# A change to a kernel

A Trainium2 kernel in Tile for eight cores. Each change is traced through the code before it is run; then its result is given, and at the end why.

## The inputs

From the reference program:

~~~python
kernel_name = 'mk_xattn_ffn_d1_seqx_r4_647808'
~~~

The reference program's inputs, by name, type and shape, before any split over the cores:

~~~text
x: bfloat16 [64, 128, 256]
ctx_1024: bfloat16 [64, 128, 256]
L0_xattn_igate_w: bfloat16 [8, 768]
L0_xattn_igate_b: bfloat16 [8]
L0_xattn_fgate_w: bfloat16 [8, 768]
L0_xattn_fgate_b: bfloat16 [8]
L0_xattn_ln_scale: bfloat16 [256]
L0_ffn_w1: bfloat16 [1024, 256]
L0_ffn_conv_w: bfloat16 [1024, 1, 3]
L0_ffn_conv_b: bfloat16 [1024]
L0_ffn_w2: bfloat16 [256, 1024]
~~~

## The kernel

This version passes the check below.

~~~python
import math
import ml_dtypes
import numpy as np
from concourse import bass, mybir
from concourse.libnrt import PhysicalAddress
from concourse.replica_groups import get_dma_mask_from_physical, logical_to_physical_core_id
AX = ("core_a", "core_b", "hbm")
BF = mybir.dt.bfloat16
F32 = mybir.dt.float32
F16 = mybir.dt.float16
I16 = mybir.dt.int16
ALU = mybir.AluOpType
ACT = mybir.ActivationFunctionType
AXL = mybir.AxisListType
ET = mybir.EngineType
NB = 8
GB = 4
FB = 2
NP = NB // FB
NH = 8
DH = 32
D = 256
HID = 1024
MAGIC = 1536.0
def input_shard_spec():
    return {"x": (AX, None, None), "ctx_1024": (AX, None, None)}
def _merge(*gens):
    todo = []
    for order, chunks in enumerate(gens):
        for i, c in enumerate(chunks):
            todo.append(((i + 0.5) / len(chunks), order, c))
    for _, _, c in sorted(todo, key=lambda t: (t[0], t[1])):
        c()
def kernel(tc, ins, outs):
    nc = tc.nc
    V, S, G, T = nc.vector, nc.scalar, nc.gpsimd, nc.tensor
    x, ctx, out = ins["x"], ins["ctx_1024"], outs[0]
    bf = ml_dtypes.bfloat16
    r = np.arange(128)
    head = np.array([4 * (n % 2) + 2 * (n // 4) + (n // 2) % 2 for n in range(NH)])
    maskh = (r[:, None] % 8 == head[None, :]).astype(np.float32)
    negm = np.where(r[:, None] <= r[None, :], 0.0, -1e30)
    cls = (r // 8) % 4
    c_b = nc.inline_tensor(np.concatenate([np.eye(128), maskh, negm], 1).astype(bf))
    abc = np.stack([cls == 3, cls < 2, (cls == 2) * 1.0 - (cls == 3) * 1.0, cls == 1, (cls > 1) * -1.0, (cls == 0) * 1.0 - (cls == 1) * 1.0], 1)
    c_f = nc.inline_tensor(np.concatenate([np.eye(128), abc], 1).astype(np.float32))
    c_h = nc.inline_tensor(np.eye(128, dtype=np.float16))
    cpool = tc.tile_pool(name="const", bufs=1)
    wpool = tc.tile_pool(name="work", bufs=2)
    ppool = tc.tile_pool(name="psum", bufs=2, space=bass.MemoryType.PSUM)
    dpool = tc.tile_pool(name="dram", bufs=1, space=bass.MemoryType.DRAM)
    with cpool as cp, wpool as wp, ppool as pp, dpool as dp:
        def aux(shape, dt, name):
            return pp.tile(shape, dt, name=name, tag="aux", bufs=2)
        cbt = cp.tile([128, 264], BF, name="cbt")
        cft = cp.tile([128, 134], F32, name="cft")
        idh = cp.tile([128, 128], F16, name="idh")
        idb, mskh, neg = cbt[:, 0:128], cbt[:, 128:136], cbt[:, 136:264]
        idf = cft[:, 0:128]
        alp, bet, gam, alp2, bet2, gam2 = (cft[:, 128 + i:129 + i] for i in range(6))
        xs = [cp.tile([128, FB, D], BF, name=f"xs{g}") for g in range(NP)]
        cx = [cp.tile([128, FB, D], BF, name=f"cx{g}") for g in range(NP)]
        xr = x[:, :, :].rearrange("b p d -> p b d")
        cr = ctx[:, :, :].rearrange("b p d -> p b d")
        wgr = cp.tile([64, 768], BF, name="wgr")
        gbr = cp.tile([128, 2], BF, name="gbr")
        w1s = cp.tile([128, 8, D], BF, name="w1s")
        w2s = cp.tile([128, 2, HID], BF, name="w2s")
        cbb = cp.tile([128, 8], BF, name="cbb")
        lnb = cp.tile([128, D], BF, name="lnb")
        cwd = dp.tile([3, HID], BF, name="cwd")
        cwb = cp.tile([128, 3, HID], BF, name="cwb")
        ld = nc.sync.dma_start
        def load_pair(g):
            ld(out=xs[g][:], in_=xr[:, g * FB:(g + 1) * FB])
            ld(out=cx[g][:], in_=cr[:, g * FB:(g + 1) * FB])
        load_pair(0)
        ld(out=cbt[:], in_=c_b[:, :])
        for i, nm in enumerate(("igate", "fgate")):
            src = ins[f"L0_xattn_{nm}_w"][:, :].unsqueeze(0).to_broadcast([4, 8, 768])
            ld(out=wgr[32 * i:32 * i + 32, :], in_=src)
        load_pair(1)
        for i, nm in enumerate(("igate", "fgate")):
            src = ins[f"L0_xattn_{nm}_b"][:].rearrange("(o n u) -> o n u", o=1, u=1).to_broadcast([16, 8, 1])
            ld(out=gbr[:, i:i + 1], in_=src)
        ld(out=cft[:], in_=c_f[:, :])
        ld(out=w1s[:], in_=ins["L0_ffn_w1"][:, :].rearrange("(m p) d -> p m d", p=128))
        ld(out=cwd[:], in_=ins["L0_ffn_conv_w"][:, :, :].rearrange("h o j -> (o j) h"))
        ld(out=idh[:], in_=c_h[:, :])
        load_pair(2)
        load_pair(3)
        ld(out=lnb[:], in_=ins["L0_xattn_ln_scale"][:].rearrange("(o n) -> o n", o=1).to_broadcast([128, D]))
        ld(out=cwb[:].rearrange("p j h -> p (j h)"), in_=cwd[:].rearrange("j h -> (j h)").rearrange("(o n) -> o n", o=1).to_broadcast([128, 3 * HID]))
        ld(out=cbb[:], in_=ins["L0_ffn_conv_b"][:].rearrange("(m p) -> p m", p=128))
        ld(out=w2s[:], in_=ins["L0_ffn_w2"][:, :].rearrange("(m p) d -> p m d", p=128))
        S.preload_act_table_set("natural_log_exp_and_others")
        ones = cp.tile([128, 128], BF, name="ones")
        G.memset(ones[:], 1.0)
        onesf = cp.tile([128, 128], F32, name="onesf")
        G.memset(onesf[:], 1.0)
        mhalf = cp.tile([128, 2], F32, name="mhalf")
        G.memset(mhalf[:], -0.5)
        lnc = cp.tile([128, 1], F32, name="lnc")
        G.memset(lnc[:], 0.5 * math.log(DH))
        mag = cp.tile([128, 1], F32, name="mag")
        G.memset(mag[:], -MAGIC)
        vaug = [cp.tile([128, FB, NH, DH + 1], BF, name=f"vaug{g}") for g in range(NP)]
        for t in vaug:
            G.memset(t[:, :, :, DH:DH + 1], 1.0)
        xqTs = [cp.tile([128, 2, FB, 130], BF, name=f"xqT{g}") for g in range(2)]
        for t in xqTs:
            G.memset(t[:, :, :, 0:1], 0.0)
            G.memset(t[:, :, :, 129:130], 0.0)
        cbf = cp.tile([128, 8], F32, name="cbf")
        wg = cp.tile([128, 6, 64], BF, name="wg")
        gbf = cp.tile([128, 2], F32, name="gbf")
        def gate_weights():
            pw = aux([128, 6, 64], BF, "pw")
            for k in range(6):
                T.transpose(pw[:, k], wgr[:, k * 128:(k + 1) * 128], idb[0:64, 0:64])
            S.copy(wg[:], pw[:])
            V.tensor_copy(gbf[:], gbr[:])
        qT = [cp.tile([128, FB, 2, 128], BF, name=f"qT{g}") for g in range(NP)]
        kT = [cp.tile([128, FB, 2, 128], BF, name=f"kT{g}") for g in range(NP)]
        lnq = {}
        def ln1(g):
            h = {}
            def ctxt():
                pt = pp.tile([128, FB, 2, 128], BF, name="pt", tag="mm")
                for f in range(FB):
                    for k in range(2):
                        T.transpose(pt[:, f, k], cx[g][:, f, k * 128:(k + 1) * 128], idb)
                S.copy(kT[g][:], pt[:])
            def stats():
                mv = wp.tile([128, FB, 2], F32, name="mv1")
                for f in range(FB):
                    st = wp.tile([128, 6], F32, name="st1")
                    V.bn_stats(st[:], xs[g][:, f])
                    V.bn_aggr(mv[:, f], st[:])
                rs = wp.tile([128, FB], F32, name="rs1")
                V.tensor_scalar(rs[:], mv[:, :, 1], 1e-5, None, op0=ALU.add)
                G.tensor_tensor(rs[:], rs[:], mhalf[:], op=ALU.pow)
                h["mv"], h["rs"] = mv, rs
            def apply():
                q = wp.tile([128, FB, D], BF, name="q")
                for f in range(FB):
                    V.tensor_scalar(q[:, f], xs[g][:, f], h["mv"][:, f, 0:1], h["rs"][:, f:f + 1], op0=ALU.subtract, op1=ALU.mult)
                pt = pp.tile([128, FB, 2, 128], BF, name="pt", tag="mm")
                for f in range(FB):
                    for k in range(2):
                        T.transpose(pt[:, f, k], q[:, f, k * 128:(k + 1) * 128], idb)
                S.copy(qT[g][:], pt[:])
            def va():
                G.tensor_copy(vaug[g][:, :, :, 0:DH], cx[g][:].rearrange("p f (h e) -> p f h e", h=NH))
            return [ctxt, stats, apply, va]
        Dm = [cp.tile([128, 2, 2, FB, 256], BF, name=f"Dm{g}") for g in range(NP)]
        en = [cp.tile([128, GB, NH], F32, name=f"en{g}") for g in range(2)]
        def gates(g):
            h = {}
            def c0():
                pz = aux([128, 2, 128], F32, "pz")
                for ty in (1, 0):
                    for k in range(6):
                        for bb in range(GB):
                            T.matmul(pz[32 * bb:32 * bb + 32, ty], lhsT=wg[:, k, 32 * ty:32 * ty + 32], rhs=(qT if k < 2 else kT)[g * 2 + bb // FB][:, bb % FB, k % 2], start=(k == 0), stop=(k == 5))
                ab = wp.tile([128, 128], F32, name="ab")
                S.activation(ab[:], pz[:, 1], ACT.Abs, bias=gbf[:, 1:2])
                S.activation(ab[:], ab[:], ACT.Exp, scale=-1.0)
                S.activation(ab[:], ab[:], ACT.Ln, bias=1.0)
                z0 = wp.tile([128, 128], F32, name="z0")
                V.tensor_scalar(z0[:], pz[:, 1], gbf[:, 1:2], 0.0, op0=ALU.add, op1=ALU.min)
                h.update(pz=pz, ab=ab, z0=z0)
            def c0b():
                pz, ab, z0 = h["pz"], h["ab"], h["z0"]
                cs = wp.tile([128, 128], F32, name="cs")
                V.tensor_tensor_scan(cs[:], z0[:], ab[:], 0.0, op0=ALU.add, op1=ALU.subtract)
                a = wp.tile([128, 128], F32, name="a")
                V.scalar_tensor_tensor(a[:], pz[:, 0], gbf[:, 0:1], cs[:], op0=ALU.add, op1=ALU.subtract)
                h.update(cs=cs, a=a)
            def c1():
                cs, a = h["cs"], h["a"]
                Mt = wp.tile([128, 128], F32, name="Mt")
                V.tensor_tensor_scan(Mt[:], a[:], a[:], -3.0e38, op0=ALU.max, op1=ALU.max)
                at = wp.tile([128, 128], F32, name="at")
                S.activation(at[:], a[:], ACT.Identity, scale=alp2, bias=bet2)
                mt = wp.tile([128, 128], F32, name="mt")
                S.activation(mt[:], Mt[:], ACT.Identity, scale=alp, bias=bet)
                Mh = wp.tile([128, 128], BF, name="Mh")
                V.tensor_copy(Mh[:], Mt[:])
                ah = wp.tile([128, 128], BF, name="ah")
                V.tensor_copy(ah[:], a[:])
                Rb = wp.tile([128, 1, 128], BF, name="Rb")
                V.scalar_tensor_tensor(Rb[:, 0], Mh[:], gam, mt[:], op0=ALU.mult, op1=ALU.add)
                Rms = []
                for hf in range(2):
                    Rm = wp.tile([128, NH // 2, 128], BF, name=f"Rm{hf}")
                    eng = V if hf == 0 else G
                    eng.tensor_tensor(Rm[:], Rb[:].to_broadcast([128, 4, 128]), mskh[:, 4 * hf:4 * hf + 4].unsqueeze(2).to_broadcast([128, 4, 128]), op=ALU.mult)
                    Rms.append(Rm)
                Lb = wp.tile([128, 128], BF, name="Lb")
                V.scalar_tensor_tensor(Lb[:], ah[:], gam2, at[:], op0=ALU.mult, op1=ALU.add)
                V.tensor_tensor(cs[:], cs[:], Mt[:], op=ALU.add)
                h.update(Rm=Rms, Lb=Lb)
            def c3():
                pm = aux([128, GB, NH], F32, "pm")
                T.matmul(pm[:], lhsT=h["cs"][:], rhs=idf.rearrange("p (b c h) -> p b c h", b=GB, c=4)[:, :, 0], start=True, stop=True)
                S.activation(en[g][:], pm[:], ACT.Exp, scale=-1.0, bias=lnc[:])
            def dm(u, hf):
                def run():
                    pd = pp.tile([128, 2, 512], F32, name="pd", tag="qk")
                    for f in range(FB):
                        T.matmul(pd[:, f], lhsT=idb, rhs=neg.unsqueeze(1).to_broadcast([128, 4, 128]), start=True, stop=False)
                    for f in range(FB):
                        p0 = 32 * (2 * u + f)
                        T.matmul(pd[:, f], lhsT=h["Lb"][p0:p0 + 32], rhs=h["Rm"][hf][p0:p0 + 32], start=False, stop=True)
                    S.activation(Dm[g * 2 + u][:, hf].rearrange("p i f s -> p f i s"), pd[:].rearrange("p f (i s) -> p f i s", i=2), ACT.Exp)
                return run
            return [c0, c0b, c1, dm(0, 0), dm(0, 1), c3, dm(1, 0), dm(1, 1)]
        mw, wts = {}, {}
        W1 = cp.tile([128, 2, 3, HID], BF, name="W1")
        W2 = cp.tile([128, 8, D], BF, name="W2")
        def wmean(nm, w):
            def run():
                junk = wp.tile([128, 2048], BF, name="junk", bufs=1)
                sa = cp.tile([128, 1], F32, name=f"sa{nm}")
                S.activation(junk[:], w[:].rearrange("p m d -> p (m d)"), ACT.Abs, accum_out=sa[:])
                mw[nm] = sa
            return run
        def wscale(nm):
            def run():
                sa = mw[nm]
                ps = aux([128, 1], F32, "ps")
                T.matmul(ps[:], lhsT=onesf[:], rhs=sa[:], start=True, stop=True)
                m_ = cp.tile([128, 1], F32, name=f"mw{nm}")
                V.tensor_scalar(m_[:], ps[:], 1.0 / (HID * D), 1e-5, op0=ALU.mult, op1=ALU.max)
                mr = cp.tile([128, 1], F32, name=f"mr{nm}")
                V.reciprocal(mr[:], m_[:])
                mw[nm] = (m_, mr)
            return run
        def wtern(nm, w):
            def run():
                wt = cp.tile([128, 2048], F16, name=f"wt{nm}")
                V.tensor_scalar(wt[:], w[:].rearrange("p m d -> p (m d)"), mw[nm][1][:], MAGIC, op0=ALU.mult, op1=ALU.add)
                V.tensor_scalar(wt[:], wt[:], MAGIC - 1.0, MAGIC + 1.0, op0=ALU.max, op1=ALU.min)
                wts[nm] = wt
            return run
        w1T = cp.tile([128, 2, HID], BF, name="w1T")
        def w1trans(k):
            def run():
                wt = wts["1"][:].rearrange("p (m d) -> p m d", m=8)
                pt = pp.tile([128, 8, 128], F16, name="ptw", tag="mm")
                for m in range(8):
                    T.transpose(pt[:, m], wt[:, m, k * 128:(k + 1) * 128], idh[:])
                V.tensor_scalar(w1T[:, k], pt[:].rearrange("p m h -> p (m h)"), -MAGIC, None, op0=ALU.add)
            return run
        def w1fold(k, j):
            def run():
                eng = V if j < 2 else G
                eng.tensor_tensor(W1[:, k, j], w1T[:, k], cwb[:, j], op=ALU.mult)
            return run
        def w2trans(half):
            def run():
                wt = wts["2"][:].rearrange("p (m d) -> p m d", m=2)
                pt = pp.tile([128, 4, 2, 128], F16, name="ptv", tag="mm")
                for kk in range(4):
                    k = half * 4 + kk
                    for m in range(2):
                        T.transpose(pt[:, kk, m], wt[:, m, k * 128:(k + 1) * 128], idh[:])
                S.activation(W2[:, half * 4:(half + 1) * 4], pt[:].rearrange("p k m d -> p k (m d)"), ACT.Identity, bias=mag[:])
            return run
        ys = [cp.tile([128, FB, D], BF, name=f"ys{g}") for g in range(NP)]
        x2s, mxs = {}, {}
        def attn(g):
            h = {}
            def qkm(hf):
                def run():
                    pq = pp.tile([128, 2, FB, 2, 128], F32, name="pq", tag="qk")
                    for f in range(FB):
                        for j in range(2):
                            for i2 in range(2):
                                p0 = 32 * (2 * hf + i2)
                                T.matmul(pq[:, i2, f, j], lhsT=kT[g][p0:p0 + 32, f, j], rhs=qT[g][p0:p0 + 32, f, j], start=True, stop=True)
                    h[hf] = pq
                return run
            def cm(hf):
                def run():
                    if hf == 0:
                        h["C"] = wp.tile([128, 2, 2, FB, 256], BF, name="C")
                    V.tensor_tensor(h["C"][:, hf].rearrange("p i f s -> p i (f s)"), h[hf][:].rearrange("p i f j s -> p i (f j s)"), Dm[g][:, hf].rearrange("p i f s -> p i (f s)"), op=ALU.mult)
                return run
            def num(f):
                def run():
                    if f == 0:
                        h["hS"] = wp.tile([128, FB, NH, DH], F32, name="hS")
                        h["sh"] = wp.tile([128, 2, FB], F32, name="sh")
                    b = g * FB + f
                    hS, sh = h["hS"], h["sh"]
                    pn = aux([128, NH, DH + 1], F32, "pn")
                    for n in range(NH):
                        i, j = n % 4, n // 4
                        T.matmul(pn[:, n], lhsT=h["C"][:, i // 2, i % 2, f, j * 128:(j + 1) * 128], rhs=vaug[g][:, f, n], start=True, stop=True)
                    den = wp.tile([128, NH, 1], F32, name="den")
                    V.scalar_tensor_tensor(den[:, :, 0], pn[:, :, DH], -1.0, en[b // GB][:, b % GB], op0=ALU.mult, op1=ALU.max)
                    V.tensor_tensor(den[:, :, 0], pn[:, :, DH], den[:, :, 0], op=ALU.max)
                    V.tensor_scalar(den[:, :, 0], den[:, :, 0], 1e-6 * math.sqrt(DH), None, op0=ALU.add)
                    V.reciprocal(den[:], den[:])
                    junk = wp.tile([128, D], BF, name="junk2")
                    V.tensor_tensor_reduce(hS[:, f], pn[:, :, 0:DH], den[:].to_broadcast([128, NH, DH]), 1.0, 0.0, ALU.mult, ALU.add, sh[:, 0, f:f + 1])
                    S.activation(junk[:], hS[:, f].rearrange("p h e -> p (h e)"), ACT.Square, accum_out=sh[:, 1, f:f + 1])
                return run
            def stat():
                h["r"], h["nmr"] = moments(h["sh"], True)
            def apply():
                t = wp.tile([128, FB, D], F32, name="t1")
                for f in range(FB):
                    S.activation(t[:, f], h["hS"][:, f].rearrange("p h e -> p (h e)"), ACT.Identity, scale=h["r"][:, f:f + 1], bias=h["nmr"][:, f:f + 1])
                    G.tensor_tensor(t[:, f], t[:, f], lnb[:], op=ALU.mult)
                h["t"] = t
            def resid():
                x2 = wp.tile([128, FB, D], F32, name="x2", bufs=4)
                mx = wp.tile([128, 4, FB], F32, name="mx")
                junk = wp.tile([128, D], BF, name="junk2")
                for f in range(FB):
                    V.tensor_tensor_reduce(x2[:, f], h["t"][:, f], xs[g][:, f], 1.0, -3.0e38, ALU.add, ALU.max, mx[:, 0, f:f + 1])
                    S.activation(junk[:], x2[:, f], ACT.Copy, accum_out=mx[:, 2, f:f + 1])
                    S.activation(junk[:], x2[:, f], ACT.Square, accum_out=mx[:, 3, f:f + 1])
                x2s[g], mxs[g] = x2, mx
            return [qkm(0), cm(0), qkm(1), cm(1), num(0), num(1), stat, apply, resid]
        def moments(s, full):
            nm = wp.tile([128, FB], F32, name="nm_")
            v = wp.tile([128, FB], F32, name="v_")
            q = wp.tile([128, FB], F32, name="q_")
            V.tensor_scalar(nm[:], s[:, 0], -1.0 / D, 0.0, op0=ALU.mult, op1=ALU.add)
            V.tensor_scalar(v[:], s[:, 1], 1.0 / D, 1e-5, op0=ALU.mult, op1=ALU.add)
            V.tensor_tensor(q[:], nm[:], nm[:], op=ALU.mult)
            V.tensor_tensor(v[:], v[:], q[:], op=ALU.subtract)
            rr = wp.tile([128, FB], F32, name="r_")
            G.tensor_tensor(rr[:], v[:], mhalf[:], op=ALU.pow)
            if full:
                V.tensor_tensor(nm[:], nm[:], rr[:], op=ALU.mult)
            return rr, nm
        def quant(g):
            h = {}
            def c0():
                V.tensor_reduce(mxs[g][:, 1], x2s[g][:], axis=AXL.X, op=ALU.min)
                h["r"], h["nm"] = moments(mxs[g][:, 2:4], False)
            def c1():
                mx, rr, nm = mxs[g], h["r"], h["nm"]
                d = wp.tile([128, 4, FB], F32, name="d_")
                V.tensor_tensor(d[:, 0], mx[:, 0], nm[:], op=ALU.add)
                V.scalar_tensor_tensor(d[:, 1], mx[:, 1], -1.0, nm[:], op0=ALU.mult, op1=ALU.subtract)
                V.tensor_tensor(d[:, 0], d[:, 0], d[:, 1], op=ALU.max)
                V.tensor_tensor(d[:, 0], d[:, 0], rr[:], op=ALU.mult)
                V.tensor_scalar(d[:, 0], d[:, 0], 1e-5, 1.0 / 127.0, op0=ALU.max, op1=ALU.mult)
                V.reciprocal(d[:, 1], d[:, 0])
                V.tensor_tensor(d[:, 1], d[:, 1], rr[:], op=ALU.mult)
                V.tensor_tensor(d[:, 2], nm[:], d[:, 1], op=ALU.mult)
                V.tensor_scalar(d[:, 2], d[:, 2], MAGIC, None, op0=ALU.add)
                V.tensor_scalar(d[:, 3], d[:, 0], mw["1"][0][:], None, op0=ALU.mult)
                h["d"] = d
            def c2():
                d = h["d"]
                ch = wp.tile([128, FB, D], F16, name="ch")
                xq = wp.tile([128, FB, D], BF, name="xq")
                for f in range(FB):
                    V.tensor_scalar(ch[:, f], x2s[g][:, f], d[:, 1, f:f + 1], d[:, 2, f:f + 1], op0=ALU.mult, op1=ALU.add)
                    G.tensor_scalar(xq[:, f], ch[:, f], -MAGIC, d[:, 3, f:f + 1], op0=ALU.add, op1=ALU.mult)
                h["xq"] = xq
            def c3():
                pt = aux([128, 2, FB, 128], BF, "ptq")
                for f in range(FB):
                    for k in range(2):
                        T.transpose(pt[:, k, f], h["xq"][:, f, k * 128:(k + 1) * 128], idb)
                S.copy(xqTs[g % 2][:, :, :, 1:129], pt[:])
            return [c0, c1, c2, c3]
        hss = {}
        def ffn1(g):
            def tile(m):
                def run():
                    if m == 0:
                        hss[g] = wp.tile([128, 8, FB * 128], BF, name="hs")
                    ph = pp.tile([128, FB * 128], F32, name="ph", tag="mm")
                    i = 0
                    for j in range(3):
                        for k in range(2):
                            T.matmul(ph[:], lhsT=W1[:, k, j, m * 128:(m + 1) * 128], rhs=xqTs[g % 2][:, k, :, j:j + 128], start=(i == 0), stop=(i == 5))
                            i += 1
                    S.activation(hss[g][:, m], ph[:], ACT.Silu, bias=cbf[:, m:m + 1])
                return run
            return [tile(m) for m in range(8)]
        def ffn2(g):
            h = {}
            def c0():
                hs = hss[g]
                ha = wp.tile([128, 8, FB * 128], I16, name="ha", bufs=1)
                V.tensor_scalar(ha[:], hs[:].bitcast(I16), 0x7FFF, None, op0=ALU.bitwise_and)
                h["hb"] = ha[:].bitcast(BF)
            def c1():
                hb = h["hb"]
                f1 = wp.tile([128, 4, FB * 128], BF, name="f1", bufs=1)
                V.tensor_tensor(f1[:], hb[:, 0:4], hb[:, 4:8], op=ALU.max)
                V.tensor_tensor(f1[:, 0:2], f1[:, 0:2], f1[:, 2:4], op=ALU.max)
                f3 = wp.tile([128, FB, 128], BF, name="f3")
                V.tensor_tensor(f3[:].rearrange("p f t -> p (f t)"), f1[:, 0], f1[:, 1], op=ALU.max)
                pf = aux([128, FB, 128], BF, "pf")
                for f in range(FB):
                    T.transpose(pf[:, f], f3[:, f], idb)
                h["pf"] = pf
            def c2():
                am = wp.tile([128, FB], F32, name="am2")
                V.tensor_reduce(am[:], h["pf"][:], axis=AXL.X, op=ALU.max)
                V.tensor_scalar(am[:], am[:], 1e-5, 1.0 / 127.0, op0=ALU.max, op1=ALU.mult)
                sb = wp.tile([128, FB, 1], BF, name="sb")
                with nc.allow_low_precision(reason="bf16 quantisation scale, the same one dequantises"):
                    V.reciprocal(sb[:, :, 0], am[:])
                dg = wp.tile([128, FB, 128], BF, name="dg")
                G.tensor_tensor(dg[:], idb.unsqueeze(1).to_broadcast([128, FB, 128]), sb[:].to_broadcast([128, FB, 128]), op=ALU.mult)
                iv = wp.tile([128, FB], F32, name="iv")
                V.reciprocal(iv[:], sb[:, :, 0])
                V.tensor_scalar(iv[:], iv[:], mw["2"][0][:], None, op0=ALU.mult)
                pb = aux([128, FB * 128], F32, "pb")
                T.matmul(pb[:], lhsT=ones[:], rhs=dg[:].rearrange("p f t -> p (f t)"), start=True, stop=True)
                sbc = wp.tile([128, 1, FB * 128], BF, name="sbc")
                S.copy(sbc[:, 0], pb[:])
                h.update(iv=iv, sbc=sbc)
            def c3():
                hi = wp.tile([128, 8, FB * 128], I16, name="hi", bufs=1)
                hq = wp.tile([128, 8, FB * 128], BF, name="hq")
                for u in range(2):
                    sl = slice(4 * u, 4 * u + 4)
                    V.tensor_tensor(hi[:, sl], hss[g][:, sl], h["sbc"][:].to_broadcast([128, 4, FB * 128]), op=ALU.mult)
                    if u == 0:
                        G.tensor_copy(hq[:, sl], hi[:, sl])
                    else:
                        S.copy(hq[:, sl], hi[:, sl])
                h["hq"] = hq
            def mm2(f):
                def run():
                    py = aux([128, D], F32, "py")
                    for k in range(8):
                        kk = (k + 4) % 8
                        T.matmul(py[:], lhsT=h["hq"][:, kk, f * 128:(f + 1) * 128], rhs=W2[:, kk], start=(k == 0), stop=(k == 7))
                    yt = wp.tile([128, D], F32, name="yt")
                    S.activation(yt[:], py[:], ACT.Copy, scale=h["iv"][:, f:f + 1])
                    G.tensor_tensor(ys[g][:, f], yt[:], x2s[g][:, f], op=ALU.add)
                    if f == FB - 1:
                        nc.sync.dma_start(out=out[g * FB:(g + 1) * FB].rearrange("b p d -> p b d"), in_=ys[g][:])
                return run
            return [c0, c1, c2, c3, mm2(0), mm2(1)]
        every = [cp.tile([128, 8, FB, D], BF, name=f"every{g}") for g in range(NP)]
        with tc.collective(replica_groups=[list(range(8))], shared_outs=[e[:] for e in every], sems=NP) as cc:
            def gather(g):
                def run():
                    for arm in tc.SwitchCoreId([ET.Pool, ET.SP], n=128):
                        rank = arm.logical % 8
                        root = logical_to_physical_core_id(arm.logical - rank, arm.node_id_4)
                        if rank == 0:
                            if g == 0:
                                cc.wait_entry_barrier(synchronizes=[e[:] for e in every])
                            n = sum(bin(get_dma_mask_from_physical(logical_to_physical_core_id(arm.logical + s, arm.node_id_4), root)).count("1") for s in range(1, 8))
                            cc.wait_inc(cc.sems[g], n, acquire=[every[g][:]])
                            for s in range(1, 8):
                                b0 = s * NB + g * FB
                                nc.sync.dma_start(out=out[b0:b0 + FB].rearrange("b p d -> p b d"), in_=every[g][:, s])
                        else:
                            pa = PhysicalAddress.from_phys(root, node_id=arm.node_id_4)
                            mask = get_dma_mask_from_physical(arm.pa.phys, root)
                            cc.remote_dma(every[g][:, rank], ys[g][:], remote_sem=cc.sems[g], pid=pa.pnc, routing_id=pa.rid, dma_engine_mask=mask)
                return run
            L, G0, A0, Q0 = [ln1(g) for g in range(NP)], gates(0), attn(0), quant(0)
            G1 = gates(1)
            with tc.manual_schedule():
                gate_weights()
                for c in (L[0][0], L[0][1], L[1][0], L[1][1], L[0][2], L[1][2], L[0][3], L[1][3]):
                    c()
                G0[0]()
                wmean("1", w1s)()
                G0[1]()
                G0[2]()
                wscale("1")()
                G0[3]()
                wtern("1", w1s)()
                G0[4]()
                G0[5]()
                A0[0]()
                A0[2]()
                w1trans(0)()
                A0[1]()
                A0[3]()
                A0[4]()
                w1trans(1)()
                A0[5]()
                G0[6]()
                L[2][0]()
                A0[6]()
                w1fold(0, 0)()
                w1fold(1, 0)()
                A0[7]()
                L[2][1]()
                G0[7]()
                A0[8]()
                L[3][0]()
                w1fold(0, 1)()
                Q0[0]()
                w1fold(1, 1)()
                L[2][2]()
                Q0[1]()
                L[3][1]()
                Q0[2]()
                L[3][2]()
                Q0[3]()
                w1fold(0, 2)()
                w1fold(1, 2)()
                L[2][3]()
                L[3][3]()
                V.tensor_copy(cbf[:], cbb[:])
                for c in G1:
                    c()
                wmean("2", w2s)()
                wscale("2")()
                wtern("2", w2s)()
            _merge([w2trans(0), w2trans(1)], attn(1))
            _merge(ffn1(0), quant(1), attn(2))
            _merge(ffn1(1), ffn2(0) + [gather(0)], quant(2), attn(3))
            _merge(ffn1(2), ffn2(1) + [gather(1)], quant(3))
            _merge(ffn1(3), ffn2(2) + [gather(2)])
            _merge(ffn2(3) + [gather(3)])
~~~

## The check

Each version is built for the chip and then run in the instruction-level simulator with its race detector on. The run must end, and the outputs must be finite and agree with the reference within bounds. A version can fail by a data race, a semaphore race, a deadlock, NaN or inf, wrong values, a read of memory that it has not written, or a refusal by the build. The simulator fills memory that was never written with NaN and refuses most reads of bytes that still belong to an earlier tile. Tile gives a tile its slot at its first write; tiles of one tag take their slots in the order in which the code first writes them, while other ready work may be reordered; a deadlock over slots is found when the kernel is built. The race detector takes semaphore waits and drains, with what follows from them, as order. Queue order serves between TensorE's matmuls and transposes, except in the row-tile case below; on another engine it does not order a compute instruction's write after an earlier compute instruction's read, whatever the distance. It also counts as data races, when nothing orders them, two engines on one PSUM bank and 32-partition quadrant, reads included; two matmuls from different row tiles of one tiling mode into one bank and quadrant; and two Pool instructions in which different Q7 cores both read or both write the same 16 partitions, the cores being counted from each operand's start partition. A wait on an engine's compute instruction covers its earlier compute instructions. Most reads of SBUF or PSUM bytes last written under another tensor's name are refused, padding included.

## Change 1, to the kernel above

~~~diff
--- before.py
+++ after.py
@@ -41,10 +41,11 @@
     maskh = (r[:, None] % 8 == head[None, :]).astype(np.float32)
     negm = np.where(r[:, None] <= r[None, :], 0.0, -1e30)
     cls = (r // 8) % 4
-    c_b = nc.inline_tensor(np.concatenate([np.eye(128), maskh, negm], 1).astype(bf))
-    abc = np.stack([cls == 3, cls < 2, (cls == 2) * 1.0 - (cls == 3) * 1.0, cls == 1, (cls > 1) * -1.0, (cls == 0) * 1.0 - (cls == 1) * 1.0], 1)
-    c_f = nc.inline_tensor(np.concatenate([np.eye(128), abc], 1).astype(np.float32))
-    c_h = nc.inline_tensor(np.eye(128, dtype=np.float16))
+    sel = np.stack([cls == 3, cls < 2, (cls == 2) * 1.0 - (cls == 3) * 1.0, cls == 1, (cls > 1) * -1.0, (cls == 0) * 1.0 - (cls == 1) * 1.0], 1)
+    c_all = nc.inline_tensor(np.concatenate([
+        np.concatenate([np.eye(128), maskh, negm], 1).astype(bf),
+        np.concatenate([np.eye(128), sel], 1).astype(np.float32).view(bf),
+        np.eye(128).astype(np.float16).view(bf)], 1))
     cpool = tc.tile_pool(name="const", bufs=1)
     wpool = tc.tile_pool(name="work", bufs=2)
     ppool = tc.tile_pool(name="psum", bufs=2, space=bass.MemoryType.PSUM)
@@ -52,14 +53,16 @@
     with cpool as cp, wpool as wp, ppool as pp, dpool as dp:
         def aux(shape, dt, name):
             return pp.tile(shape, dt, name=name, tag="aux", bufs=2)
-        cbt = cp.tile([128, 264], BF, name="cbt")
-        cft = cp.tile([128, 134], F32, name="cft")
-        idh = cp.tile([128, 128], F16, name="idh")
-        idb, mskh, neg = cbt[:, 0:128], cbt[:, 128:136], cbt[:, 136:264]
+        cst = cp.tile([128, 660], BF, name="cst")
+        idb, mskh, neg = cst[:, 0:128], cst[:, 128:136], cst[:, 136:264]
+        cft = cst[:, 264:532].bitcast(F32)
+        idh = cst[:, 532:660].bitcast(F16)
         idf = cft[:, 0:128]
         alp, bet, gam, alp2, bet2, gam2 = (cft[:, 128 + i:129 + i] for i in range(6))
-        xs = [cp.tile([128, FB, D], BF, name=f"xs{g}") for g in range(NP)]
-        cx = [cp.tile([128, FB, D], BF, name=f"cx{g}") for g in range(NP)]
+        xa = [cp.tile([128, n, D], BF, name=f"xa{i}") for i, n in enumerate((FB, FB, 2 * FB))]
+        ca = [cp.tile([128, n, D], BF, name=f"ca{i}") for i, n in enumerate((FB, FB, 2 * FB))]
+        xs = [xa[0][:], xa[1][:], xa[2][:, 0:FB], xa[2][:, FB:2 * FB]]
+        cx = [ca[0][:], ca[1][:], ca[2][:, 0:FB], ca[2][:, FB:2 * FB]]
         xr = x[:, :, :].rearrange("b p d -> p b d")
         cr = ctx[:, :, :].rearrange("b p d -> p b d")
         wgr = cp.tile([64, 768], BF, name="wgr")
@@ -71,24 +74,21 @@
         cwd = dp.tile([3, HID], BF, name="cwd")
         cwb = cp.tile([128, 3, HID], BF, name="cwb")
         ld = nc.sync.dma_start
-        def load_pair(g):
-            ld(out=xs[g][:], in_=xr[:, g * FB:(g + 1) * FB])
-            ld(out=cx[g][:], in_=cr[:, g * FB:(g + 1) * FB])
-        load_pair(0)
-        ld(out=cbt[:], in_=c_b[:, :])
+        def load(i, lo, hi):
+            ld(out=xa[i][:], in_=xr[:, lo:hi])
+            ld(out=ca[i][:], in_=cr[:, lo:hi])
+        load(0, 0, FB)
+        ld(out=cst[:], in_=c_all[:, :])
         for i, nm in enumerate(("igate", "fgate")):
             src = ins[f"L0_xattn_{nm}_w"][:, :].unsqueeze(0).to_broadcast([4, 8, 768])
             ld(out=wgr[32 * i:32 * i + 32, :], in_=src)
-        load_pair(1)
+        load(1, FB, 2 * FB)
         for i, nm in enumerate(("igate", "fgate")):
             src = ins[f"L0_xattn_{nm}_b"][:].rearrange("(o n u) -> o n u", o=1, u=1).to_broadcast([16, 8, 1])
             ld(out=gbr[:, i:i + 1], in_=src)
-        ld(out=cft[:], in_=c_f[:, :])
         ld(out=w1s[:], in_=ins["L0_ffn_w1"][:, :].rearrange("(m p) d -> p m d", p=128))
         ld(out=cwd[:], in_=ins["L0_ffn_conv_w"][:, :, :].rearrange("h o j -> (o j) h"))
-        ld(out=idh[:], in_=c_h[:, :])
-        load_pair(2)
-        load_pair(3)
+        load(2, 2 * FB, 4 * FB)
         ld(out=lnb[:], in_=ins["L0_xattn_ln_scale"][:].rearrange("(o n) -> o n", o=1).to_broadcast([128, D]))
         ld(out=cwb[:].rearrange("p j h -> p (j h)"), in_=cwd[:].rearrange("j h -> (j h)").rearrange("(o n) -> o n", o=1).to_broadcast([128, 3 * HID]))
         ld(out=cbb[:], in_=ins["L0_ffn_conv_b"][:].rearrange("(m p) -> p m", p=128))
@@ -119,7 +119,6 @@
             for k in range(6):
                 T.transpose(pw[:, k], wgr[:, k * 128:(k + 1) * 128], idb[0:64, 0:64])
             S.copy(wg[:], pw[:])
-            V.tensor_copy(gbf[:], gbr[:])
         qT = [cp.tile([128, FB, 2, 128], BF, name=f"qT{g}") for g in range(NP)]
         kT = [cp.tile([128, FB, 2, 128], BF, name=f"kT{g}") for g in range(NP)]
         lnq = {}
@@ -151,13 +150,15 @@
                         T.transpose(pt[:, f, k], q[:, f, k * 128:(k + 1) * 128], idb)
                 S.copy(qT[g][:], pt[:])
             def va():
-                G.tensor_copy(vaug[g][:, :, :, 0:DH], cx[g][:].rearrange("p f (h e) -> p f h e", h=NH))
+                G.tensor_copy(vaug[g][:, :, :, 0:DH], cx[g].rearrange("p f (h e) -> p f h e", h=NH))
             return [ctxt, stats, apply, va]
         Dm = [cp.tile([128, 2, 2, FB, 256], BF, name=f"Dm{g}") for g in range(NP)]
         en = [cp.tile([128, GB, NH], F32, name=f"en{g}") for g in range(2)]
         def gates(g):
             h = {}
             def c0():
+                if g == 0:
+                    V.tensor_copy(gbf[:], gbr[:])
                 pz = aux([128, 2, 128], F32, "pz")
                 for ty in (1, 0):
                     for k in range(6):
@@ -250,12 +251,12 @@
                 wt = wts["1"][:].rearrange("p (m d) -> p m d", m=8)
                 pt = pp.tile([128, 8, 128], F16, name="ptw", tag="mm")
                 for m in range(8):
-                    T.transpose(pt[:, m], wt[:, m, k * 128:(k + 1) * 128], idh[:])
-                V.tensor_scalar(w1T[:, k], pt[:].rearrange("p m h -> p (m h)"), -MAGIC, None, op0=ALU.add)
+                    T.transpose(pt[:, m], wt[:, m, k * 128:(k + 1) * 128], idh)
+                S.activation(w1T[:, k], pt[:].rearrange("p m h -> p (m h)"), ACT.Identity, bias=mag[:])
             return run
         def w1fold(k, j):
             def run():
-                eng = V if j < 2 else G
+                eng = V if j == 2 and k == 1 else G
                 eng.tensor_tensor(W1[:, k, j], w1T[:, k], cwb[:, j], op=ALU.mult)
             return run
         def w2trans(half):
@@ -265,12 +266,12 @@
                 for kk in range(4):
                     k = half * 4 + kk
                     for m in range(2):
-                        T.transpose(pt[:, kk, m], wt[:, m, k * 128:(k + 1) * 128], idh[:])
+                        T.transpose(pt[:, kk, m], wt[:, m, k * 128:(k + 1) * 128], idh)
                 S.activation(W2[:, half * 4:(half + 1) * 4], pt[:].rearrange("p k m d -> p k (m d)"), ACT.Identity, bias=mag[:])
             return run
         ys = [cp.tile([128, FB, D], BF, name=f"ys{g}") for g in range(NP)]
         x2s, mxs = {}, {}
-        def attn(g):
+        def attn(g, fast=False):
             h = {}
             def qkm(hf):
                 def run():
@@ -304,6 +305,9 @@
                     V.tensor_tensor(den[:, :, 0], pn[:, :, DH], den[:, :, 0], op=ALU.max)
                     V.tensor_scalar(den[:, :, 0], den[:, :, 0], 1e-6 * math.sqrt(DH), None, op0=ALU.add)
                     V.reciprocal(den[:], den[:])
+                    if fast:
+                        V.tensor_tensor(hS[:, f], pn[:, :, 0:DH], den[:].to_broadcast([128, NH, DH]), op=ALU.mult)
+                        return
                     junk = wp.tile([128, D], BF, name="junk2")
                     V.tensor_tensor_reduce(hS[:, f], pn[:, :, 0:DH], den[:].to_broadcast([128, NH, DH]), 1.0, 0.0, ALU.mult, ALU.add, sh[:, 0, f:f + 1])
                     S.activation(junk[:], hS[:, f].rearrange("p h e -> p (h e)"), ACT.Square, accum_out=sh[:, 1, f:f + 1])
@@ -325,7 +329,30 @@
                     S.activation(junk[:], x2[:, f], ACT.Copy, accum_out=mx[:, 2, f:f + 1])
                     S.activation(junk[:], x2[:, f], ACT.Square, accum_out=mx[:, 3, f:f + 1])
                 x2s[g], mxs[g] = x2, mx
-            return [qkm(0), cm(0), qkm(1), cm(1), num(0), num(1), stat, apply, resid]
+            def fstat():
+                h["mv"], h["r"] = bn_moments([h["hS"][:, f].rearrange("p h e -> p (h e)") for f in range(FB)])
+            def fapply():
+                t = wp.tile([128, FB, D], F32, name="t1")
+                for f in range(FB):
+                    V.scalar_tensor_tensor(t[:, f], h["hS"][:, f].rearrange("p h e -> p (h e)"), h["mv"][:, f, 0:1], lnb[:], op0=ALU.subtract, op1=ALU.mult)
+                h["t"] = t
+            def fresid():
+                x2 = wp.tile([128, FB, D], F32, name="x2", bufs=4)
+                for f in range(FB):
+                    V.scalar_tensor_tensor(x2[:, f], h["t"][:, f], h["r"][:, f:f + 1], xs[g][:, f], op0=ALU.mult, op1=ALU.add)
+                x2s[g] = x2
+            head = [qkm(0), cm(0), qkm(1), cm(1), num(0), num(1)]
+            return head + ([fstat, fapply, fresid] if fast else [stat, apply, resid])
+        def bn_moments(rows):
+            mv = wp.tile([128, FB, 2], F32, name="mv2")
+            rr = wp.tile([128, FB], F32, name="rr2")
+            for f in range(FB):
+                st = wp.tile([128, 6], F32, name="st2")
+                V.bn_stats(st[:], rows[f])
+                V.bn_aggr(mv[:, f], st[:])
+            V.tensor_scalar(rr[:], mv[:, :, 1], 1e-5, None, op0=ALU.add)
+            G.tensor_tensor(rr[:], rr[:], mhalf[:], op=ALU.pow)
+            return mv, rr
         def moments(s, full):
             nm = wp.tile([128, FB], F32, name="nm_")
             v = wp.tile([128, FB], F32, name="v_")
@@ -339,9 +366,17 @@
             if full:
                 V.tensor_tensor(nm[:], nm[:], rr[:], op=ALU.mult)
             return rr, nm
-        def quant(g):
+        def quant(g, fast=False):
             h = {}
             def c0():
+                if fast:
+                    mxs[g] = wp.tile([128, 4, FB], F32, name="mx")
+                    mv, h["r"] = bn_moments([x2s[g][:, f] for f in range(FB)])
+                    h["nm"] = wp.tile([128, FB], F32, name="nm_")
+                    V.tensor_scalar(h["nm"][:], mv[:, :, 0], -1.0, None, op0=ALU.mult)
+                    V.tensor_reduce(mxs[g][:, 0], x2s[g][:], axis=AXL.X, op=ALU.max)
+                    V.tensor_reduce(mxs[g][:, 1], x2s[g][:], axis=AXL.X, op=ALU.min)
+                    return
                 V.tensor_reduce(mxs[g][:, 1], x2s[g][:], axis=AXL.X, op=ALU.min)
                 h["r"], h["nm"] = moments(mxs[g][:, 2:4], False)
             def c1():
@@ -364,7 +399,7 @@
                 xq = wp.tile([128, FB, D], BF, name="xq")
                 for f in range(FB):
                     V.tensor_scalar(ch[:, f], x2s[g][:, f], d[:, 1, f:f + 1], d[:, 2, f:f + 1], op0=ALU.mult, op1=ALU.add)
-                    G.tensor_scalar(xq[:, f], ch[:, f], -MAGIC, d[:, 3, f:f + 1], op0=ALU.add, op1=ALU.mult)
+                    (V if fast else G).tensor_scalar(xq[:, f], ch[:, f], -MAGIC, d[:, 3, f:f + 1], op0=ALU.add, op1=ALU.mult)
                 h["xq"] = xq
             def c3():
                 pt = aux([128, 2, FB, 128], BF, "ptq")
@@ -467,58 +502,18 @@
                             mask = get_dma_mask_from_physical(arm.pa.phys, root)
                             cc.remote_dma(every[g][:, rank], ys[g][:], remote_sem=cc.sems[g], pid=pa.pnc, routing_id=pa.rid, dma_engine_mask=mask)
                 return run
-            L, G0, A0, Q0 = [ln1(g) for g in range(NP)], gates(0), attn(0), quant(0)
-            G1 = gates(1)
+            L, G0, G1 = [ln1(g) for g in range(NP)], gates(0), gates(1)
+            A0, Q0 = attn(0, True), quant(0, True)
+            w1f = [w1fold(k, j) for j in range(3) for k in range(2)]
             with tc.manual_schedule():
-                gate_weights()
-                for c in (L[0][0], L[0][1], L[1][0], L[1][1], L[0][2], L[1][2], L[0][3], L[1][3]):
+                for c in (L[0][0], gate_weights, L[0][1], L[1][0], L[1][1], L[0][2], L[1][2], wmean("1", w1s),
+                          G0[0], L[0][3], L[2][1], G0[1], G0[2], L[1][3], wscale("1"), G0[3],
+                          L[2][0], L[3][1], L[2][2], wtern("1", w1s), G0[4], A0[0], A0[1], L[3][0], A0[2], A0[3], L[3][2],
+                          w1trans(0), w1trans(1), *w1f[:4], A0[4], A0[5], G0[5], A0[6], A0[7], G1[0],
+                          A0[8], G1[1], Q0[0], G0[6], G0[7], Q0[1], G1[2], Q0[2], w1f[4], w1f[5], Q0[3],
+                          L[2][3], L[3][3], G1[3], G1[4], G1[5], G1[6], G1[7], wmean("2", w2s), wscale("2"), wtern("2", w2s)):
                     c()
-                G0[0]()
-                wmean("1", w1s)()
-                G0[1]()
-                G0[2]()
-                wscale("1")()
-                G0[3]()
-                wtern("1", w1s)()
-                G0[4]()
-                G0[5]()
-                A0[0]()
-                A0[2]()
-                w1trans(0)()
-                A0[1]()
-                A0[3]()
-                A0[4]()
-                w1trans(1)()
-                A0[5]()
-                G0[6]()
-                L[2][0]()
-                A0[6]()
-                w1fold(0, 0)()
-                w1fold(1, 0)()
-                A0[7]()
-                L[2][1]()
-                G0[7]()
-                A0[8]()
-                L[3][0]()
-                w1fold(0, 1)()
-                Q0[0]()
-                w1fold(1, 1)()
-                L[2][2]()
-                Q0[1]()
-                L[3][1]()
-                Q0[2]()
-                L[3][2]()
-                Q0[3]()
-                w1fold(0, 2)()
-                w1fold(1, 2)()
-                L[2][3]()
-                L[3][3]()
                 V.tensor_copy(cbf[:], cbb[:])
-                for c in G1:
-                    c()
-                wmean("2", w2s)()
-                wscale("2")()
-                wtern("2", w2s)()
             _merge([w2trans(0), w2trans(1)], attn(1))
             _merge(ffn1(0), quant(1), attn(2))
             _merge(ffn1(1), ffn2(0) + [gather(0)], quant(2), attn(3))
~~~

### Trace

1. Hunks in order.
   - Constants: three inline tensors become `c_all`, 660 bf16 columns.
   - Tiles: `cst` replaces `cbt`, `cft`, `idh`. `xs`, `cx` become views of `xa`, `ca`.
   - Loads: one constant DMA, and one load for groups 2 and 3.
   - `gbf` copy moves from `gate_weights` to gates `c0` with `g == 0`.
   - `va` uses `cx[g]` as a view.
   - `w1trans` evacuates on ScalarE with `mag`; `w1fold` runs on Pool except (1,2).
   - `attn`, `quant` gain `fast` forms, with `bn_moments` (tags mv2, rr2, st2).
   - The order inside `manual_schedule` is rewritten, touching tags aux, mm, qk, `en`, `Dm`, `W1`.

2. Constants. Widths: 128+8+128 = 264 bf16. The float32 part is 128+6 = 134 columns, viewed as 268 bf16. The float16 part is 128. The total is 660, which matches `cst`. Slices 0:264, 264:532 and 532:660 match. The float32 view starts at byte 528, a multiple of 4; the float16 view starts at byte 1064, a multiple of 2. The Trainium skill, on SBUF, asks only that an operand start at a multiple of its element size. `sel` columns keep the order of `abc`. This closes.

3. Inputs. `xa[2]` holds 4 batches, and `load(2, 2 * FB, 4 * FB)` fills batches 4 to 7; `xs[2]` is 0:2 and `xs[3]` is 2:4. `xs[g][:, f]` on a view works as on a tile, and `cx[g].rearrange` splits only the last dimension. All four groups have a writer before any reader.

4. `gbf`. Is it written before use? In `c0` of gates(0), `V.tensor_copy(gbf[:], gbr[:])` precedes `bias=gbf[:, 1:2]`, and `G1` comes later. It is closed by that line.

5. `w1trans`. ScalarE reads float16 PSUM and writes bf16 SBUF; the PSUM page lets ScalarE read any dtype. `mag` is memset to -MAGIC before. `W1` writes on Pool read SBUF only (`w1T`, `cwb`). `w1f` runs in the order (0,0),(1,0),(0,1),(1,1),(0,2),(1,2); items 0 to 3 come by `*w1f[:4]`, then 4 and 5. All six slices of `W1` are written before ffn1.

6. The new order, slots first.
   - mm: pt of L[0][0], L[1][0], L[0][2], L[1][2], L[2][0], L[2][2], L[3][0], L[3][2], then ptw twice. Each is evacuated in its own call, so two slots suffice.
   - aux: pw, pz (G0), ps, then pn, pn. pz is last read in `G0[1]`, before ps and pn need slots. ps takes pw's slot, and pn takes pz's.
   - qk: pd of G0[3], pd of G0[4], pq of A0[0] (read in A0[1]), pq of A0[2] (read in A0[3]). Each predecessor has been read.
   - mv1: L[0][1], L[1][1], then L[2][1] after L[0][2] has read the first, and L[3][1] after L[1][2]. L[2][2] and L[3][2] follow. No cycle shows.

7. The new order, data. Which producer does each attention stage need?
   - A0[0], `qkm(0)`: `kT[0]`, `qT[0]`, from L[0][0] and L[0][2], earlier.
   - A0[1], A0[3]: `Dm[0][:, 0]` and `Dm[0][:, 1]`, from `dm(0, 0)` = G0[3] and `dm(0, 1)` = G0[4], earlier.
   - A0[4], `num(0)`: `vaug[0]`, from L[0][3], earlier, and `en[b // GB][:, b % GB]`. With g = 0, f = 0, b is 0, so this is `en[0][:, 0]`.

8. Who writes `en[0]`? The only writer of `en[g]` is `c3`: `S.activation(en[g][:], pm[:], ACT.Exp, scale=-1.0, bias=lnc[:])`. The gates list is `[c0, c0b, c1, dm(0, 0), dm(0, 1), c3, dm(1, 0), dm(1, 1)]`, so c3 is index 5. The new tuple has `A0[4], A0[5], G0[5], A0[6]`. Thus `num(0)` and `num(1)` are issued before `G0[5]`. In the version before the change `G0[5]()` stood ahead of `A0[0]()`.

9. Could the order be repaired by scheduling? Dependencies follow the order in which the code traces accesses. Read then write gives a write-after-read edge, which holds `c3` behind `num`. There is no edge the other way. `V.scalar_tensor_tensor(den[:, :, 0], pn[:, :, DH], -1.0, en[b // GB][:, b % GB], ...)` therefore reads `en[0][:, 0]`, and for f = 1 `en[0][:, 1]`, with nothing written there. `en0` is a `cp` tile of its own name, with no memset and no earlier write. The suspicion does not close. It holds on every schedule.

10. Remaining places.
   - G1[0] needs `qT`, `kT` of groups 2 and 3: L[2][0], L[3][0], L[2][2], L[3][2] all precede.
   - `G0[6]`, `G0[7]` write `Dm[1]` before attn(1). `G1[5]` writes `en[1]` before attn(2).
   - Lb and Rm of G0 are last read in G0[7], before G1[2], and have two slots besides.
   - `fapply` uses `h["mv"][:, f, 0:1]`, and `fresid` multiplies by `r` afterwards: (hS − mean)·ln·r + xs equals the old form.
   - `quant` fast: `nm` is the negated mean, `mx[:, 0]` the maximum, `mx[:, 1]` the minimum, all written before `c1` reads them. Rows 2 and 3 of `mx` are not read there.
   - `sh` is created in `num` and never touched on the fast path.
   - `cbf` is written before ffn1. `mw["1"]` is a tuple by wscale, before Q0[1].

11. Weighing. The one finding is the read of `en[0]` ahead of its only writer, for batches 0 and 1, certain on every schedule. It is met in the first attention's denominator. Unwritten memory there holds NaN, but the read itself comes first. How the builder handles a tile whose first access is a read is not printed, which leaves a small chance that the fault shows as a build failure or a hang. The forecast is a failure by a read of memory that was never written.

Verdict before the run: it reads memory that it has not written, or goes out of bounds (chance of passing: 3 in 100).

### Result

The version read memory that it had not written, or went out of bounds.

~~~text
concourse.bass_interp.WorkerFailure: Worker process crashed during simulation: 1 (exit code 1), 2 (exit code 1), 3 (exit code 1), 4 (exit code 1), 5 (exit code 1), 6 (exit code 1), 7 (exit code 1), 8 (exit code 1)
Worker 1 raised RuntimeError: Attempt to read data for sbuf tensor en0_178 (id: 46) accessed memory that's uninitialized
(The other workers' errors are in this exception's `raised`, and on stderr.)
~~~

## Trying a fix

Step 8 found this fault, and steps 7 and 9 support it. The message's `en0_178` is the tile `en0`, which `num(0)`, that is `A0[4]`, reads before `G0[5]` writes it. The repair must put that writer ahead of `A0[4]`.

~~~diff
--- before.py
+++ after.py
@@ -510,5 +510,5 @@
                           G0[0], L[0][3], L[2][1], G0[1], G0[2], L[1][3], wscale("1"), G0[3],
                           L[2][0], L[3][1], L[2][2], wtern("1", w1s), G0[4], A0[0], A0[1], L[3][0], A0[2], A0[3], L[3][2],
-                          w1trans(0), w1trans(1), *w1f[:4], A0[4], A0[5], G0[5], A0[6], A0[7], G1[0],
+                          w1trans(0), w1trans(1), *w1f[:4], G0[5], A0[4], A0[5], A0[6], A0[7], G1[0],
                           A0[8], G1[1], Q0[0], G0[6], G0[7], Q0[1], G1[2], Q0[2], w1f[4], w1f[5], Q0[3],
                           L[2][3], L[3][3], G1[3], G1[4], G1[5], G1[6], G1[7], wmean("2", w2s), wscale("2"), wtern("2", w2s)):
~~~

`c3` now fills all of `en[0]` before `num(0)` and `num(1)` read it. The tag aux runs `pw`, `pz`, `ps`, `pm`, `pn`, `pn`, `pz`; each tile has its last reader traced before its slot is needed, so no deadlock follows. `cs` is final after `G0[2]` and `G1[1]` takes another slot. The remaining risk is a fault later in the fast path or in the Pool folds, which the early stop could have hidden; none shows in the code. Chance of passing: 90 in 100.

The patched version passed the check.

The run confirms that with `G0[5]` ahead of `A0[4]` the check passes, so no further fault lay behind the first on the simulated path; the version was not run on a chip. The patch cures the fault by giving the read its producer. It gives up only the placement of `c3` after the two `num` calls and keeps the rest of the change. The printed code shows no second place to mend.

## Why change 1 failed

A value must be traced as written before it is traced as read: Tile builds its dependencies from the order of accesses, so a writer traced later can only be held behind the reader. The printed call order shows the late writer, and the message shows the read. Before the change the hand-written call order alone protected these lines. On a chip (not run) the denominator's floor would come from whatever bytes SBUF held, so the results would be unreliable there too.

The trace in hindsight. Step 8 decided it by finding the only writer and its index; step 9, which showed that no dependency can bring the write forward, holds too. The result settles the doubt in step 11 whether a first access that is a read might fail in the build or hang: the program was built, and the simulator refused the read. Step 6's slot walk is borne out by that build, since a deadlock over slots would be found there. The patched version has another `aux` order, with `pm` ahead of the two `pn`, and it was built and ran as well. Its pass bears out step 10's remaining places, tested together and not one by one. The trace named no second fault, and none showed.

To carry over. When a hand-written call order is rearranged, map each list index back to its closure and check that every tile that a call reads, whether its reader or its writer was moved, has its writer earlier in the new order, above all constant-pool tiles that no memset fills.
